# A change to a kernel

A Trainium2 kernel in raw Bass. Each change is traced through the code before it is run; then its result is given, and at the end why.

## The inputs

From the reference program:

~~~python
kernel_name = 'mk_adj_resnorm_d1_adj_r2_1f7e69'
_drawn_inputs = setup_inputs
def setup_inputs(seed: int=0):
    np.random.seed(seed)
    _w = jnp.asarray
    def _rec_inputs():
        import jax
        import jax.numpy as jnp
        _gk = jax.random.key(seed)
        x = -0.0001071 + 1.001 * jax.random.normal(jax.random.fold_in(_gk, 1), (8, 1500, 64), jnp.float32)
        _w = (1.0 + jnp.arange(1500, dtype=jnp.float32)) ** (-0.5)
        _w = _w / _w.mean()
        _pij = jnp.clip(0.0106667 * _w[:, None] * _w[None, :], 0.0, 1.0)
        _a = jax.random.uniform(jax.random.fold_in(_gk, 2), (8, 1500, 1500)) < _pij
        _af = _a.astype(jnp.float32)
        adj = _af
        return (x, adj)
    x, adj = _rec_inputs()
    def _L0_gnn_setup():
        import jax, jax.numpy as jnp
        import numpy as np
        B, N, F = (2, 1500, 64)
        H, OUT, ATT = (4, 16, 16)
        DENSITY = 0.01
        key = jax.random.key(seed)
        ks = jax.random.split(key, 6)
        h = jax.random.normal(ks[0], (B, N, F), dtype=jnp.float32)
        a = (jax.random.uniform(ks[1], (B, N, N)) < DENSITY).astype(jnp.float32)
        glorot = lambda k, shape: jax.random.uniform(k, shape, jnp.float32, -1.0, 1.0) * jnp.sqrt(6.0 / (shape[-2] + shape[-1]))
        kernel = glorot(ks[2], (H, F, OUT))
        attention_kernel = glorot(ks[3], (H, F, ATT))
        attention_kernel_2 = glorot(ks[4], (H, F, ATT))
        bias = jax.random.normal(ks[5], (1, 1, H, OUT), dtype=jnp.float32) * 0.01
        return {'h': h, 'a': a, 'kernel': kernel, 'attention_kernel': attention_kernel, 'attention_kernel_2': attention_kernel_2, 'bias': bias}
    _L0_gnn_all = _L0_gnn_setup()
    _L0_gnn_in = {k: v for k, v in _L0_gnn_all.items() if k in ('kernel', 'attention_kernel', 'attention_kernel_2', 'bias')}
    del _L0_gnn_all
    return {'x': x, 'adj': adj, 'L0_gnn_kernel': _L0_gnn_in['kernel'], 'L0_gnn_attention_kernel': _L0_gnn_in['attention_kernel'], 'L0_gnn_attention_kernel_2': _L0_gnn_in['attention_kernel_2'], 'L0_gnn_bias': _L0_gnn_in['bias']}
def setup_inputs(seed=0):
    import zlib
    import numpy as np
    out = dict(_drawn_inputs(seed))
    spreads = {}
    factors = {'L0_gnn_bias': 7.56}
    for name, (base, spread) in spreads.items():
        noise = np.random.default_rng([zlib.crc32(name.encode()), seed]).standard_normal(out[name].shape)
        drawn = base * np.exp(spread * noise) if base else spread * noise
        out[name] = jnp.asarray(drawn.astype(out[name].dtype))
    for name, factor in factors.items():
        out[name] = (out[name] * factor).astype(out[name].dtype)
    return out
~~~

## The kernel

This version passes the check below. Parts that the changes do not touch are left out, as marked.

~~~python
from contextlib import ExitStack
import concourse.bass as bass
from concourse import mybir
F32 = mybir.dt.float32
BF16 = mybir.dt.bfloat16
I32 = mybir.dt.int32
ALU = mybir.AluOpType
ACT = mybir.ActivationFunctionType
AX_X = mybir.AxisListType.X
P = 128
B, N, F, H, D = 8, 1500, 64, 4, 16
T = 125
NT = N // T
SJ = 4
# ... lines 15 to 22 stand in the diff
GAIN = 4.0
SCALE = 0.05
EPS = 1e-5
SELF_PART = (0, 0, 1, 1, 0, 2)
OTHER_PART = (0, 1, 0, 1, 2, 0)
# ... lines 28 to 34 stand in the diff
CONSTS = 13
STACK_DMAS = 2 * H * len(SELF_PART)
XT_ROUNDS = 2
# ... lines 38 to 47 stand in the diff
            return ctx.enter_context(nc.sbuf_tensor(name, shape, dt))
        def sem(name):
            return ctx.enter_context(nc.semaphore(name))
        w_proj = sb("w_proj", [F, 2 * HF], F32)
        w_val = sb("w_val", [F, HF], F32)
        bias_rep = sb("bias_rep", [P, HF], F32)
        ident = sb("ident", [P, P], F32)
        head_sum = sb("head_sum", [P, 2 * H], F32)
        x_sb = [sb(f"x_sb{p}", [P, NT, F], F32) for p in range(2)]
        xT = sb("xT", [F, N], F32)
        proj = sb("proj", [P, N], F32)
        rest = sb("rest", [P, N], F32)
        parts = [sb(f"part{k}", [P, N], BF16) for k in range(3)]
        self_st = [sb(f"self_st{p}", [KR, H, N], BF16) for p in range(2)]
        other_st = [sb(f"other_st{p}", [KR, H, NPAD], BF16) for p in range(2)]
        vals = [sb(f"vals{p}", [P, NT, H, OW], F32) for p in range(2)]
        stage = sb("stage", [P, SJ, N], F32)
        am1 = [sb(f"am1_{k}", [P, SJ, NPAD], BF16) for k in range(2)]
        shift = sb("shift", [P, H, NT, T], BF16)
        probs = sb("probs", [P, 3, H, W], F32)
        relu_dve = sb("relu_dve", [P, 2, W], F32)
# ... lines 69 to 72 left out
        yb = sb("yb", [P, SJ, HF], F32)
        sq = sb("sq", [P, SJ, HF], F32)
        mean = sb("mean", [P, SJ], F32)
        cent = [sb(f"cent{p}", [P, NT, HF], F32) for p in range(2)]
        var = sb("var", [P, NT], F32)
        rstd = sb("rstd", [P, NT], F32)
# ... lines 79 to 82 left out
        safe = [sb(f"safe{p}", [1, 1], I32) for p in range(2)]
# ... lines 84 to 88 left out
        numer = ctx.enter_context(nc.psum_tensor("numer", [P, 512], F32))
        misc = ctx.enter_context(nc.psum_tensor("misc", [P, 512], F32))
        weights_in = sem("weights_in")
        x_in = sem("x_in")
        stage_in = [sem(f"stage_in{j}") for j in range(SJ)]
        stage_free = sem("stage_free")
        consts = sem("consts")
        misc_full = sem("misc_full")
        misc_free = sem("misc_free")
        splits = sem("splits")
        stacks_in = sem("stacks_in")
        scored = sem("scored")
        half = sem("half")
        leaky_act = sem("leaky_act")
        leaky_dve = sem("leaky_dve")
        masked = sem("masked")
        expd = sem("expd")
        pv_done = sem("pv_done")
        numer_free = sem("numer_free")
        resid = sem("resid")
        squared = sem("squared")
        epi = sem("epi")
        mean_ready = sem("mean_ready")
        centered = sem("centered")
        newton = sem("newton")
        rstd_ready = sem("rstd_ready")
        normed = sem("normed")
# ... lines 116 to 119 left out
        safe_ready = sem("safe_ready")
        big_adj_in = sem("big_adj_in")
        big_scored = sem("big_scored")
        big_read = sem("big_read")
        big_max = sem("big_max")
        big_turned = sem("big_turned")
        big_parts = sem("big_parts")
        shift_in = sem("shift_in")
        shift_zeroed = sem("shift_zeroed")
# ... lines 129 to 137 stand in the diff
                sp.dma_start(x_sb[buf][0:T, :, :],
                             x[b, :, :].rearrange("(j p) f -> p j f", p=T)).then_inc(x_in, 16)
            def load_adj(b, tile, j):
# ... lines 141 to 148 stand in the diff
                                     parts[OTHER_PART[g]][HF + h * D:HF + (h + 1) * D, :]).then_inc(stacks_in, 16)
            sp.sem_inc(shift_zeroed, 16)
            sp.sem_inc(stored[0], 16)
            sp.sem_inc(stored[1], 16)
            load_x(0, 0)
            sp.dma_start(w_proj[:, 0:HF].rearrange("f (h d) -> f h d", h=H),
                         w_self.rearrange("h f d -> f h d")).then_inc(weights_in, 16)
            sp.dma_start(w_proj[:, HF:2 * HF].rearrange("f (h d) -> f h d", h=H),
                         w_other.rearrange("h f d -> f h d")).then_inc(weights_in, 16)
            sp.dma_start(w_val[:, :].rearrange("f (h d) -> f h d", h=H),
                         w_feat.rearrange("h f d -> f h d")).then_inc(weights_in, 16)
            sp.dma_start(bias_rep[:, :],
                         bias.rearrange("a b h d -> (a b) (h d)").broadcast_to([P, HF])).then_inc(weights_in, 16)
            for j in range(SJ):
                load_adj(0, j, j)
            sp.wait_ge(splits, SPLITS - 1)
            sp.wait_ge(consts, CONSTS)
# ... lines 166 to 212 stand in the diff
            pool.sem_inc(normed, 1)
            pool.memset(ident[:, :], 0.0).then_inc(consts, 1)
            pool.memset(head_sum[:, :], 1.0).then_inc(consts, 1)
            pool.memset(shift[:, :, :, :], 0.0).then_inc(consts, 1)
            for p in range(2):
                pool.memset(vals[p][:, :, :, :], 0.0).then_inc(consts, 1)
                pool.memset(other_st[p][:, :, N:NPAD], 0.0).then_inc(consts, 1)
# ... lines 220 to 223 left out
            pool.affine_select(out=head_sum[:, :], in_=head_sum[:, :], compare_op=ALU.is_ge, fill=0.0, base=0,
                               pattern=[[-D, 2 * H]], channel_multiplier=1).then_inc(consts, 1)
# ... lines 226 to 239 left out
            def convert(buf, j):
                pool.sem_inc(gate, 1)
                pool.tensor_scalar(am1[buf][0:T, j, 0:N], stage[0:T, j, :], -1.0, 1.0,
                                   ALU.add, ALU.mult).then_inc(stage_free, 1)
            def split(done):
                pool.sem_inc(gate, 1)
                pool.tensor_scalar(parts[0][:, :], proj[:, :], 1.0, 0.0, ALU.mult, ALU.add).then_inc(splits, 1)
                pool.wait_ge(splits, done + 1)
                pool.tensor_tensor(rest[:, :], proj[:, :], parts[0][:, :], ALU.subtract).then_inc(splits, 1)
                pool.wait_ge(splits, done + 2)
                pool.sem_inc(gate, 1)
                pool.tensor_scalar(parts[1][:, :], rest[:, :], 1.0, 0.0, ALU.mult, ALU.add).then_inc(splits, 1)
                pool.wait_ge(splits, done + 3)
                pool.tensor_tensor(rest[:, :], rest[:, :], parts[1][:, :], ALU.subtract).then_inc(splits, 1)
                pool.wait_ge(splits, done + 4)
                pool.sem_inc(gate, 1)
# ... lines 256 to 294 stand in the diff
            pe.wait_ge(consts, CONSTS)
            pe.wait_ge(weights_in, 64)
            def xT_round(buf, r, n):
                pe.wait_ge(misc_free, n)
                for k in range(3):
                    j = 6 * r + 2 * k
                    m = nc.tensor.transpose(misc[:, k * T:(k + 1) * T],
                                            x_sb[buf][0:T, j:j + 2, :].rearrange("p j f -> p (j f)"),
                                            ident[0:T, 0:T])
                m.then_inc(misc_full, 1)
            def proj_round(r, n):
                pe.wait_ge(misc_free, n)
# ... lines 307 to 324 left out
            def prep_round(buf, r, n, split_done):
                if r < XT_ROUNDS:
                    xT_round(buf, r, n)
                elif r < PROJ_ROUNDS:
                    proj_round(r - XT_ROUNDS, n)
                elif r < VALS_ROUNDS:
                    vals_round(r - PROJ_ROUNDS, n)
                else:
                    norms_round(r - VALS_ROUNDS, n, split_done)
            def out_round(n):
                pe.wait_ge(misc_free, n)
                for j in range(SJ):
                    m = nc.tensor.transpose(misc[0:T, j * P:(j + 1) * P], o_sb[:, j * T:(j + 1) * T], ident[:, :])
                m.then_inc(misc_full, 1)
# ... lines 339 to 454 stand in the diff
            dve.sem_inc(big_read, 1)
            dve.sem_inc(misc_free, 1)
            dve.sem_inc(numer_free, 1)
            dve.sem_inc(pv_done, 3)
            def take(buf, r, n, flags):
                dve.wait_ge(misc_full, n)
                if r < XT_ROUNDS:
# ... lines 462 to 465 left out
                    m.then_inc(misc_free, 1)
# ... lines 467 to 475 left out
                elif r == VALS_ROUNDS:
                    nc.vector.reduce_max(norm[0:T, 0:2 * H],
                                         misc[0:T, 0:NT * 2 * H].rearrange("p (c k) -> p k c", k=2 * H),
                                         axis=AX_X).then_inc(misc_free, 1)
                elif r == VALS_ROUNDS + 1:
                    nc.vector.reduce_max(norm_t[0:2 * H, 0:1], misc[0:2 * H, 0:P], axis=AX_X).then_inc(misc_free, 1)
                else:
                    nc.vector.reduce_max(flag_f[0:1, 0:1], misc[0:1, 0:H], axis=AX_X).then_inc(flag, 1)
                    nc.vector.reduce_max(flag_f[0:1, 1:2], misc[0:1, H:2 * H], axis=AX_X).then_inc(misc_free, 1)
                    dve.wait_ge(misc_free, n + 1)
                    dve.wait_ge(flag, flags + 1)
                    nc.vector.tensor_tensor(flag_f[0:1, 2:3], flag_f[0:1, 0:1], flag_f[0:1, 1:2],
                                            ALU.mult).then_inc(flag, 1)
                    dve.wait_ge(flag, flags + 2)
                    nc.vector.tensor_scalar(flag_f[0:1, 3:4], flag_f[0:1, 2:3], 1.0 / 16, SAFE * SAFE,
# ... lines 491 to 549 stand in the diff
                                            ALU.mult).then_inc(misc_free, 1)
                elif step == 4:
                    dve.wait_ge(misc_free, misc_n + 1)
                    nc.vector.tensor_tensor(ob[0:T, :, :], ob[0:T, :, :],
# ... lines 554 to 632 stand in the diff
    import concourse.bacc as _bacc
    from concourse import mybir as _mybir
    from concourse.bass_utils import run_bass_kernel_spmd as _run
    nc = _bacc.Bacc("TRN2", target_bir_lowering=False, num_devices=1)
    arrays, args = {}, []
# ... lines 638 to 641 left out
    out = nc.dram_tensor("out", (B, N, F), F32, kind="ExternalOutput").ap()
# ... lines 643 to 645 left out
~~~

## The check

Each version is built for the chip and then run in the instruction-level simulator with its race detector on. The run must end, and the outputs must be finite and agree with the reference within bounds. A version can fail by a data race, a semaphore race, a deadlock, NaN or inf, wrong values, a read of memory that it has not written, or a refusal by the build. The simulator fills memory that was never written with NaN and refuses most reads of bytes that still belong to an earlier tile.

## Change 1, to the kernel above

~~~diff
--- before.py
+++ after.py
@@ -15,8 +15,10 @@
 W = SJ * T
 NS = NT // SJ
 NPAD = 1536
-PAIRS = 2 * NT
-QB = NS * PAIRS
+UNITS = H * NT
+UB = NS * UNITS
+BANKS = 6
+LEAD = 4
 HF = H * D
 OW = 32
 BIG = 2.0 ** 100
@@ -28,7 +30,8 @@
 KR = D * len(SELF_PART)
 SAFE = 60.0
 ROOT_STEPS = 3
-NEWTON = NS + 2 + 3 * ROOT_STEPS
+ROOT = 3 + 3 * ROOT_STEPS
+NEWTON = NS + ROOT - 1
 SPLITS = 6
 MAXIMA = NT * H
 PARTS = 7
@@ -38,10 +41,15 @@
 PROJ_ROUNDS = XT_ROUNDS + NS
 VALS_ROUNDS = PROJ_ROUNDS + 2
 PREP_ROUNDS = VALS_ROUNDS + 3
-PREP_AT = [*range(4, 4 + 2 * VALS_ROUNDS, 2), 40, 43, 46]
-OUT_AT = [PAIRS * (s + 1) + 4 for s in range(NS - 1)]
-FINISH_AFTER = (2, 6, 7, 8, 9, 10, 11, 12, 18)
 ROUNDS = PREP_ROUNDS + NS
+PREP_AT = [26, 30, 34, 38, 42, 58, 62, 78, 82, 88]
+OUT_AT = 6
+FINISH_AT = (3, 9, 13, 15, 17, 19, 21, 23, 29)
+ROOT_AT = 33
+_USES = [n for _, n in sorted([(u, n) for n, u in enumerate(PREP_AT)] + [(UNITS * k + OUT_AT, -1 - k) for k in range(NS)])]
+PREP_PLACE = [1 + _USES.index(k) for k in range(PREP_ROUNDS)]
+OUT_PLACE = [1 + _USES.index(-1 - k) for k in range(NS)]
+OUT_PLACE_LAST = [1, 2, 3]
 def gat_layer(nc, x, adj, w_feat, w_self, w_other, bias, out):
     with ExitStack() as ctx:
         def sb(name, shape, dt):
@@ -129,9 +137,16 @@
         gate = sem("gate")
         stored = [sem(f"stored{p}") for p in range(2)]
         block = ctx.enter_context(nc.Block())
-        def at(i, par, per, n):
-            return i * (2 * per) + (par * per + n)
-        NEXT = lambda i, par: 2 * i + 1 if par == 0 else (2 * i + 2) % B
+        def at(b, per, n):
+            return b * per + n
+        def use(b, n):
+            return b * ROUNDS + (PREP_ROUNDS - 1 + n)
+        def batches(eng, batch):
+            batch(0, 0, first=True)
+            with eng.Fori(0, B // 2 - 1) as i:
+                batch(2 * i + 1, 1)
+                batch(2 * i + 2, 0)
+            batch(B - 1, 1, last=True)
         @block.sync
         def _(sp):
             def load_x(b, buf):
@@ -141,8 +156,8 @@
                 sp.dma_start(stage[0:T, j, :], adj[b, tile * T:(tile + 1) * T, :]).then_inc(stage_in[j], 16)
             def stack(buf):
                 for g in range(len(SELF_PART)):
+                    rows = slice(g * D, (g + 1) * D)
                     for h in range(H):
-                        rows = slice(g * D, (g + 1) * D)
                         sp.dma_start(self_st[buf][rows, h, :],
                                      parts[SELF_PART[g]][h * D:(h + 1) * D, :]).then_inc(stacks_in, 16)
                         sp.dma_start(other_st[buf][rows, h, 0:N],
@@ -166,47 +181,55 @@
             stack(0)
             def shift_rows(k):
                 return shift[T + k:T + k + 1, :, :, :].rearrange("p h j n -> p (h j) n")
-            def large_scores(i, par):
+            def large_scores(b):
                 with sp.Fori(0, NT) as t:
-                    sp.wait_ge(big_read, at(i, par, MAXIMA, 1) + t * H)
-                    sp.dma_start(rest[0:T, :], adj[2 * i + par, bass.ts(t, T), :]).then_inc(big_adj_in, 16)
-                sp.wait_ge(big_parts, at(i, par, PARTS, PARTS))
+                    sp.wait_ge(big_read, at(b, MAXIMA, 1) + t * H)
+                    sp.dma_start(rest[0:T, :], adj[b, bass.ts(t, T), :]).then_inc(big_adj_in, 16)
+                sp.wait_ge(big_parts, at(b, PARTS, PARTS))
                 for k in range(3):
                     sp.dma_start(shift_rows(k), max_part[k][:, :]).then_inc(shift_in, 16)
-            with sp.Fori(0, B // 2) as i:
-                for par in range(2):
-                    sp.wait_ge(safe_ready, at(i, par, 1, 1))
-                    sp.sem_inc(gate, 1)
-                    small = sp.value_load(safe[par][0:1, 0:1], min_val=0, max_val=1)
+            def store(b, par):
+                sp.wait_ge(normed, at(b, 1, 2))
+                sp.dma_start(out[b, :, :].rearrange("(j p) f -> p j f", p=T),
+                             cent[par][0:T, :, :]).then_inc(stored[par], 16)
+            def batch(b, par, first=False, last=False):
+                sp.wait_ge(safe_ready, at(b, 1, 1))
+                sp.sem_inc(gate, 1)
+                small = sp.value_load(safe[par][0:1, 0:1], min_val=0, max_val=1)
+                with sp.If(small == 0):
+                    large_scores(b)
+                with sp.Else():
+                    sp.sem_inc(big_adj_in, 16 * NT)
+                    sp.sem_inc(shift_in, 16 * 3)
+                for st in range(NS):
+                    if not (last and st == NS - 1):
+                        for j in range(SJ):
+                            sp.wait_ge(stage_free, at(b, NT, st * SJ + j + SJ + 1))
+                            if st == NS - 1:
+                                load_adj(b + 1, j, j)
+                            else:
+                                load_adj(b, (st + 1) * SJ + j, j)
+                    if st == 1:
+                        if not last:
+                            sp.wait_ge(resid, at(b, NS, 1))
+                            load_x(b + 1, 1 - par)
+                            sp.wait_ge(splits, at(b, SPLITS, 2 * SPLITS - 1))
+                            stack(1 - par)
+                        if not first:
+                            store(b - 1, 1 - par)
+                if last:
+                    store(b, par)
+                else:
                     with sp.If(small == 0):
-                        large_scores(i, par)
-                    with sp.Else():
-                        sp.sem_inc(big_adj_in, 16 * NT)
-                        sp.sem_inc(shift_in, 16 * 3)
-                    sp.wait_ge(resid, at(i, par, NS, 1))
-                    load_x(NEXT(i, par), 1 - par)
-                    for st in range(NS):
-                        last = st == NS - 1
-                        for j in range(SJ):
-                            sp.wait_ge(stage_free, at(i, par, NT, st * SJ + j + SJ + 1))
-                            load_adj(NEXT(i, par) if last else 2 * i + par, j if last else (st + 1) * SJ + j, j)
-                        if st == 1:
-                            sp.wait_ge(splits, at(i, par, SPLITS, 2 * SPLITS - 1))
-                            stack(1 - par)
-                    with sp.If(small == 0):
-                        sp.wait_ge(masked, at(i, par, QB, QB + 1))
+                        sp.wait_ge(masked, at(b, UB, UB + 1))
                         sp.dma_start(shift[T:P, :, :, :].rearrange("p h j n -> p (h j) n"),
                                      zero_row[0:3, :].unsqueeze(1).broadcast_to([3, MAXIMA, T])
                                      ).then_inc(shift_zeroed, 16)
                     with sp.Else():
                         sp.sem_inc(shift_zeroed, 16)
-                    sp.wait_ge(normed, at(i, par, 1, 2))
-                    sp.dma_start(out[2 * i + par, :, :].rearrange("(j p) f -> p j f", p=T),
-                                 cent[par][0:T, :, :]).then_inc(stored[par], 16)
+            batches(sp, batch)
             for p in range(2):
                 sp.wait_ge(stored[p], 16 * (B // 2) + 16)
-            sp.wait_ge(shift_zeroed, 16 * (B + 1))
-            sp.wait_ge(stacks_in, 16 * STACK_DMAS * (B + 1))
         @block.gpsimd
         def _(pool):
             pool.sem_inc(stage_free, SJ)
@@ -256,39 +279,44 @@
                 pool.tensor_scalar(parts[2][:, :], rest[:, :], 1.0, 0.0, ALU.mult, ALU.add).then_inc(splits, 1)
                 pool.wait_ge(splits, done + 5)
                 pool.tensor_tensor(rest[:, :], proj[:, :], proj[:, :], ALU.mult).then_inc(splits, 1)
-            def center(i, par, st):
-                rows = cent[par][0:T, st * SJ:(st + 1) * SJ, :]
-                pool.wait_ge(mean_ready, at(i, par, NS, st + 1))
+            def center(b, par, st):
+                buf = par if st >= 0 else 1 - par
+                rows = cent[buf][0:T, st % NS * SJ:(st % NS + 1) * SJ, :]
+                pool.wait_ge(mean_ready, at(b, NS, st + 1))
                 if st == 0:
-                    pool.wait_ge(stored[par], 16 * i + 16)
-                pool.tensor_tensor(rows, yb[0:T, :, :],
-                                   mean[0:T, :].unsqueeze(2).broadcast_to([T, SJ, HF]),
+                    pool.wait_ge(stored[par], (b - par) * 8 + 16)
+                pool.tensor_tensor(rows, yb[0:T, :, :], mean[0:T, :].unsqueeze(2).broadcast_to([T, SJ, HF]),
                                    ALU.subtract).then_inc(centered, 1)
-                pool.wait_ge(centered, at(i, par, NS, st + 1))
+                pool.wait_ge(centered, at(b, NS, st + 1))
                 pool.tensor_tensor(sq[0:T, :, :], rows, rows, ALU.mult).then_inc(squared, 1)
+            def scale_rows(b, par):
+                pool.wait_ge(rstd_ready, at(b, 1, 1))
+                pool.tensor_tensor(cent[par][0:T, :, :], cent[par][0:T, :, :],
+                                   rstd[0:T, :].unsqueeze(2).broadcast_to([T, NT, HF]), ALU.mult).then_inc(normed, 1)
             pool.wait_ge(misc_free, 1 + PROJ_ROUNDS)
             split(0)
             for j in range(SJ):
                 pool.wait_ge(stage_in[j], 16)
                 convert(0, j)
-            with pool.Fori(0, B // 2) as i:
-                for par in range(2):
-                    for st in range(NS):
-                        pool.wait_ge(masked, at(i, par, QB, st * PAIRS + 1))
+            def batch(b, par, first=False, last=False):
+                for st in range(NS):
+                    if not (last and st == NS - 1):
+                        pool.wait_ge(masked, at(b, UB, st * UNITS + 1))
                         for j in range(SJ):
-                            pool.wait_ge(stage_in[j], at(i, par, 16 * NS, 16 * (st + 2)))
+                            pool.wait_ge(stage_in[j], at(b, 16 * NS, 16 * (st + 2)))
                             convert((par * NS + st + 1) % 2, j)
-                        if st == 0:
-                            pool.wait_ge(misc_free, at(i, par, ROUNDS, PREP_ROUNDS + 1 + PROJ_ROUNDS))
-                            pool.wait_ge(stacks_in, at(i, par, 16 * STACK_DMAS, 16 * STACK_DMAS))
-                            split(at(i, par, SPLITS, SPLITS))
-                        else:
-                            center(i, par, st - 1)
-                    center(i, par, NS - 1)
-                    pool.wait_ge(rstd_ready, at(i, par, 1, 1))
-                    pool.tensor_tensor(cent[par][0:T, :, :], cent[par][0:T, :, :],
-                                       rstd[0:T, :].unsqueeze(2).broadcast_to([T, NT, HF]),
-                                       ALU.mult).then_inc(normed, 1)
+                    if not (first and st == 0):
+                        center(b, par, st - 1)
+                    if st == 0:
+                        if not last:
+                            pool.wait_ge(misc_free, use(b, PREP_PLACE[PROJ_ROUNDS - 1]) + 1)
+                            pool.wait_ge(stacks_in, at(b, 16 * STACK_DMAS, 16 * STACK_DMAS))
+                            split(at(b, SPLITS, SPLITS))
+                        if not first:
+                            scale_rows(b - 1, 1 - par)
+            batches(pool, batch)
+            center(B, 0, -1)
+            scale_rows(B - 1, 1)
         @block.tensor
         def _(pe):
             pe.sem_inc(masked, 1)
@@ -339,116 +367,109 @@
             pe.wait_ge(x_in, 16)
             for r in range(PREP_ROUNDS):
                 prep_round(0, r, r + 1, SPLITS)
-            def scores(q, par):
-                st, c, g = q // PAIRS, (q // 2) % NT, q % 2
-                for k in range(2):
-                    h = 2 * g + k
-                    m = nc.tensor.matmul(z[:, 2 * (q % 3) + k, 0:W], other_st[par][0:KR, h, c * T:c * T + P],
-                                         self_st[par][0:KR, h, st * W:(st + 1) * W], start=True, stop=False,
-                                         skip_group_check=True)
-                m.then_inc(scored, 1)
-            def masks(q, par):
-                st, c, g = q // PAIRS, (q // 2) % NT, q % 2
-                nc.tensor.matmul(z[:, 2 * (q % 3), 0:W], other_st[par][0:KR, 2 * g, c * T:c * T + P],
-                                 self_st[par][0:KR, 2 * g, st * W:(st + 1) * W], start=False, stop=True,
-                                 skip_group_check=True)
-                for k in range(2):
-                    for j in range(SJ):
-                        m = nc.tensor.matmul(z[:, 2 * (q % 3) + k, j * T:(j + 1) * T],
-                                             am1[(par * NS + st) % 2][:, j, c * T:c * T + P],
-                                             shift[:, 2 * g + k, st * SJ + j, :], start=False, stop=True,
-                                             skip_group_check=True)
+            def scores(u, b, par, again=False):
+                st, c, h = u // UNITS, (u // H) % NT, u % H
+                if not again:
+                    pe.wait_ge(expd, at(b, UB, u + 1))
+                m = nc.tensor.matmul(z[:, u % BANKS, 0:W], other_st[par][0:KR, h, c * T:c * T + P],
+                                     self_st[par][0:KR, h, st * W:(st + 1) * W], start=not again, stop=again,
+                                     skip_group_check=True)
+                if not again:
+                    m.then_inc(scored, 1)
+            def masks(u, b, par):
+                st, c, h = u // UNITS, (u // H) % NT, u % H
+                for j in range(SJ):
+                    m = nc.tensor.matmul(z[:, u % BANKS, j * T:(j + 1) * T],
+                                         am1[(par * NS + st) % 2][:, j, c * T:c * T + P],
+                                         shift[:, h, st * SJ + j, :], start=False, stop=True, skip_group_check=True)
                 m.then_inc(masked, 1)
-            def values(c, par, slot):
+            def values(t, b, par):
+                pe.wait_ge(expd, at(b, UB, H * (t + 1) + BANKS))
+                if t % NT == 0:
+                    pe.wait_ge(numer_free, at(b, NS, t // NT + 1))
                 for h in range(H):
-                    m = nc.tensor.matmul(numer[h * OW:(h + 1) * OW, 0:W], vals[par][0:T, c, h, :],
-                                         probs[0:T, slot, h, :], start=c == 0, stop=c == NT - 1,
+                    m = nc.tensor.matmul(numer[h * OW:(h + 1) * OW, 0:W], vals[par][0:T, t % NT, h, :],
+                                         probs[0:T, t % 3, h, :], start=t % NT == 0, stop=t % NT == NT - 1,
                                          skip_group_check=True)
                 m.then_inc(pv_done, 1)
-            def large_scores(i, par):
-                pe.wait_ge(expd, at(i, par, QB, 3))
+            def large_scores(b, par):
+                pe.wait_ge(expd, at(b, UB, BANKS))
                 pe.sem_inc(gate, 1)
                 with pe.Fori(0, NT) as t:
                     for h in range(H):
-                        pe.wait_ge(big_read, at(i, par, MAXIMA, h) + t * H)
+                        pe.wait_ge(big_read, at(b, MAXIMA, h) + t * H)
                         for k in range(NS):
                             m = nc.tensor.matmul(z[0:T, 3 * (h % 2) + k, 0:W],
                                                  self_st[par][0:KR, h, bass.ts(t, T)],
                                                  other_st[par][0:KR, h, k * W:(k + 1) * W], start=True, stop=True,
                                                  skip_group_check=True)
                         m.then_inc(big_scored, 1)
-                pe.wait_ge(big_parts, at(i, par, PARTS, 3))
+                pe.wait_ge(big_parts, at(b, PARTS, 3))
                 nc.tensor.transpose(z[:, 0, 0:P], row_max[:, :], ident[:, :]).then_inc(big_turned, 1)
-                pe.wait_ge(big_parts, at(i, par, PARTS, PARTS))
+                pe.wait_ge(big_parts, at(b, PARTS, PARTS))
+            def batch(b, par, first=False, last=False):
+                pe.wait_ge(stacks_in, at(b, 16 * STACK_DMAS, 16 * STACK_DMAS))
+                pe.wait_ge(safe_ready, at(b, 1, 1))
+                pe.sem_inc(gate, 1)
+                small = pe.value_load(safe[par][0:1, 0:1], min_val=0, max_val=1)
+                with pe.If(small == 0):
+                    large_scores(b, par)
+                with pe.Else():
+                    pe.sem_inc(big_scored, MAXIMA)
+                    pe.sem_inc(big_turned, 1)
+                for u in range(LEAD):
+                    scores(u, b, par)
+                for u in range(UB):
+                    if u == 0:
+                        pe.wait_ge(shift_in, at(b, 48, 48))
+                        pe.wait_ge(shift_zeroed, at(b, 16, 16))
+                    if u % UNITS == 0:
+                        pe.wait_ge(stage_free, at(b, NT, SJ + SJ * (u // UNITS + 1)))
+                    if u % 2 == 0:
+                        pe.wait_ge(leaky_act, at(b, UB // 2, u // 2 + 1))
+                        scores(u, b, par, again=True)
+                    else:
+                        pe.wait_ge(leaky_dve, at(b, UB // 2, u // 2 + 1))
+                    masks(u, b, par)
+                    if u + LEAD < UB:
+                        scores(u + LEAD, b, par)
+                    if u % H == 1:
+                        if u > H:
+                            values(u // H - 1, b, par)
+                        elif not first:
+                            values(NS * NT - 1, b - 1, 1 - par)
+                    if u in PREP_AT and not last:
+                        n = PREP_AT.index(u)
+                        if n == 0:
+                            pe.wait_ge(x_in, at(b, 16, 32))
+                        prep_round(1 - par, n, use(b, PREP_PLACE[n]), at(b, SPLITS, 2 * SPLITS))
+                    if u % UNITS == OUT_AT and not (first and u == OUT_AT):
+                        k = u // UNITS
+                        pe.wait_ge(numer_free, at(b, NS, k + 1))
+                        out_round(use(b, (OUT_PLACE_LAST if last else OUT_PLACE)[k]))
             pe.wait_ge(shift_ready, 1)
-            with pe.Fori(0, B // 2) as i:
-                for par in range(2):
-                    pe.wait_ge(stacks_in, at(i, par, 16 * STACK_DMAS, 16 * STACK_DMAS))
-                    pe.wait_ge(safe_ready, at(i, par, 1, 1))
-                    pe.sem_inc(gate, 1)
-                    small = pe.value_load(safe[par][0:1, 0:1], min_val=0, max_val=1)
-                    with pe.If(small == 0):
-                        large_scores(i, par)
-                    with pe.Else():
-                        pe.sem_inc(big_scored, MAXIMA)
-                        pe.sem_inc(big_turned, 1)
-                    prep, epilogues = 0, 0
-                    for q in range(2):
-                        pe.wait_ge(expd, at(i, par, QB, q + 1))
-                        scores(q, par)
-                    for q in range(QB):
-                        st, c, g = q // PAIRS, (q // 2) % NT, q % 2
-                        if q == 0:
-                            pe.wait_ge(shift_in, at(i, par, 48, 48))
-                            pe.wait_ge(shift_zeroed, at(i, par, 16, 16))
-                        if q % PAIRS == 0:
-                            pe.wait_ge(stage_free, at(i, par, NT, SJ + SJ * (st + 1)))
-                        pe.wait_ge(leaky_act, at(i, par, QB, q + 1))
-                        pe.wait_ge(leaky_dve, at(i, par, QB, q + 1))
-                        masks(q, par)
-                        if q + 2 < QB:
-                            pe.wait_ge(expd, at(i, par, QB, q + 3))
-                            scores(q + 2, par)
-                        if g == 1 and q > 1:
-                            t = q // 2 - 1
-                            pe.wait_ge(expd, at(i, par, QB, q + 2))
-                            if t % NT == 0:
-                                pe.wait_ge(numer_free, at(i, par, NS, t // NT + 1))
-                            values(t % NT, par, t % 3)
-                        if q in PREP_AT:
-                            if prep == 0:
-                                pe.wait_ge(x_in, at(i, par, 16, 32))
-                            prep_round(1 - par, prep, at(i, par, ROUNDS, PREP_ROUNDS + prep + epilogues + 1),
-                                       at(i, par, SPLITS, 2 * SPLITS))
-                            prep += 1
-                        if q in OUT_AT:
-                            pe.wait_ge(numer_free, at(i, par, NS, epilogues + 2))
-                            out_round(at(i, par, ROUNDS, PREP_ROUNDS + prep + epilogues + 1))
-                            epilogues += 1
-                    pe.wait_ge(expd, at(i, par, QB, QB + 3))
-                    values(NT - 1, par, (NS * NT - 1) % 3)
-                    pe.wait_ge(numer_free, at(i, par, NS, NS + 1))
-                    out_round(at(i, par, ROUNDS, PREP_ROUNDS + ROUNDS))
+            batches(pe, batch)
+            values(NS * NT - 1, B - 1, 1)
+            pe.wait_ge(numer_free, at(B, NS, 1))
+            out_round(use(B - 1, NS + 1))
         @block.scalar
         def _(act):
-            act.sem_inc(expd, 3)
-            def leaky(q):
-                bank = z[0:T, 2 * (q % 3), 0:W]
+            act.sem_inc(expd, BANKS)
+            def relu(u, b):
+                bank = z[0:T, u % BANKS, 0:W]
+                act.wait_ge(scored, at(b, UB, u + 1))
                 nc.scalar.activation(bank, bank, ACT.Relu, scale=GAIN).then_inc(leaky_act, 1)
-            with act.Fori(0, B // 2) as i:
-                for par in range(2):
-                    act.wait_ge(scored, at(i, par, QB, 1))
-                    leaky(0)
-                    for q in range(QB):
-                        if q + 1 < QB:
-                            act.wait_ge(scored, at(i, par, QB, q + 2))
-                            leaky(q + 1)
-                        act.wait_ge(masked, at(i, par, QB, q + 2))
-                        if q % 2 == 0:
-                            act.wait_ge(pv_done, at(i, par, NS * NT, q // 2 + 1))
-                        nc.scalar.activation(probs[0:T, (q // 2) % 3, 2 * (q % 2):2 * (q % 2) + 2, :],
-                                             z[0:T, 2 * (q % 3):2 * (q % 3) + 2, 0:W], ACT.Exp,
-                                             scale=SCALE).then_inc(expd, 1)
+            def batch(b, par, first=False, last=False):
+                relu(0, b)
+                for u in range(UB):
+                    if u % 2 == 0 and u + 2 < UB:
+                        relu(u + 2, b)
+                    act.wait_ge(masked, at(b, UB, u + 2))
+                    if u % H == 0:
+                        act.wait_ge(pv_done, at(b, NS * NT, u // H + 1))
+                    nc.scalar.activation(probs[0:T, (u // H) % 3, u % H, :], z[0:T, u % BANKS, 0:W], ACT.Exp,
+                                         scale=SCALE).then_inc(expd, 1)
+            batches(act, batch)
         @block.vector
         def _(dve):
             dve.sem_inc(resid, 1)
@@ -491,59 +512,59 @@
                                             ALU.mult, ALU.is_le).then_inc(flag, 1)
                     dve.wait_ge(flag, flags + 3)
                     nc.vector.tensor_copy(safe[buf][0:1, 0:1], flag_f[0:1, 3:4]).then_inc(safe_ready, 1)
-            def large_scores(i, par):
+            def large_scores(b):
                 with dve.Fori(0, NT) as t:
-                    dve.wait_ge(big_adj_in, at(i, par, 16 * NT, 16) + t * 16)
+                    dve.wait_ge(big_adj_in, at(b, 16 * NT, 16) + t * 16)
                     nc.vector.tensor_scalar(rest[0:T, :], rest[0:T, :], -1.0, BIG,
                                             ALU.add, ALU.mult).then_inc(big_max, 1)
                     for h in range(H):
-                        dve.wait_ge(big_max, at(i, par, MAXIMA + NT, h + 1) + t * (H + 1))
-                        dve.wait_ge(big_scored, at(i, par, MAXIMA, h + 1) + t * H)
+                        dve.wait_ge(big_max, at(b, MAXIMA + NT, h + 1) + t * (H + 1))
+                        dve.wait_ge(big_scored, at(b, MAXIMA, h + 1) + t * H)
                         nc.vector.tensor_tensor(proj[0:T, :].rearrange("p (k n) -> p k n", k=NS),
                                                 z[0:T, 3 * (h % 2):3 * (h % 2) + 3, 0:W],
                                                 rest[0:T, :].rearrange("p (k n) -> p k n", k=NS),
                                                 ALU.add).then_inc(big_read, 1)
-                        dve.wait_ge(big_read, at(i, par, MAXIMA, h + 2) + t * H)
+                        dve.wait_ge(big_read, at(b, MAXIMA, h + 2) + t * H)
                         nc.vector.reduce_max(row_max[0:T, bass.ds(h * NT + t, 1)], proj[0:T, :],
                                              axis=AX_X).then_inc(big_max, 1)
                 mx, tmp = row_max[0:T, 0:MAXIMA], row_tmp[0:T, 0:MAXIMA]
-                dve.wait_ge(big_max, at(i, par, MAXIMA + NT, MAXIMA + NT))
+                dve.wait_ge(big_max, at(b, MAXIMA + NT, MAXIMA + NT))
                 nc.vector.tensor_scalar(tmp, mx, -BIG / 1024, None, ALU.is_gt).then_inc(big_parts, 1)
-                dve.wait_ge(big_parts, at(i, par, PARTS, 1))
+                dve.wait_ge(big_parts, at(b, PARTS, 1))
                 nc.vector.scalar_tensor_tensor(tmp, mx, -1.0, tmp, ALU.mult, ALU.mult).then_inc(big_parts, 1)
-                dve.wait_ge(big_parts, at(i, par, PARTS, 2))
+                dve.wait_ge(big_parts, at(b, PARTS, 2))
                 nc.vector.scalar_tensor_tensor(mx, tmp, 1.0 + GAIN, tmp, ALU.mult, ALU.min).then_inc(big_parts, 1)
-                dve.wait_ge(big_turned, at(i, par, 1, 1))
+                dve.wait_ge(big_turned, at(b, 1, 1))
                 turned, left = z[0:MAXIMA, 0, 0:T], row_tmp[0:MAXIMA, 0:T]
                 nc.vector.tensor_copy(max_part[0][:, :], turned).then_inc(big_parts, 1)
-                dve.wait_ge(big_parts, at(i, par, PARTS, 4))
+                dve.wait_ge(big_parts, at(b, PARTS, 4))
                 nc.vector.tensor_tensor(left, turned, max_part[0][:, :], ALU.subtract).then_inc(big_parts, 1)
-                dve.wait_ge(big_parts, at(i, par, PARTS, 5))
+                dve.wait_ge(big_parts, at(b, PARTS, 5))
                 nc.vector.tensor_copy(max_part[1][:, :], left).then_inc(big_parts, 1)
-                dve.wait_ge(big_parts, at(i, par, PARTS, 6))
+                dve.wait_ge(big_parts, at(b, PARTS, 6))
                 nc.vector.tensor_tensor(max_part[2][:, :], left, max_part[1][:, :],
                                         ALU.subtract).then_inc(big_parts, 1)
-            def leaky(q, i, par):
-                bank = z[0:T, 2 * (q % 3) + 1, 0:W]
-                dve.wait_ge(scored, at(i, par, QB, q + 1))
-                nc.vector.tensor_scalar(relu_dve[0:T, q % 2, :], bank, 0.0, GAIN,
+            def leaky(u, b):
+                bank, v = z[0:T, u % BANKS, 0:W], u // 2
+                dve.wait_ge(scored, at(b, UB, u + 1))
+                nc.vector.tensor_scalar(relu_dve[0:T, v % 2, :], bank, 0.0, GAIN,
                                         ALU.max, ALU.mult).then_inc(half, 1)
-                dve.wait_ge(half, at(i, par, QB, q + 1))
-                nc.vector.tensor_tensor(bank, bank, relu_dve[0:T, q % 2, :],
-                                        ALU.add).then_inc(leaky_dve, 1)
-            def finish(step, st, i, par, misc_n):
+                dve.wait_ge(half, at(b, UB // 2, v + 1))
+                nc.vector.tensor_tensor(bank, bank, relu_dve[0:T, v % 2, :], ALU.add).then_inc(leaky_dve, 1)
+            def finish(step, st, b, par, misc_n):
+                buf, t0 = par if st >= 0 else 1 - par, st % NS * SJ
                 summed = misc[0:T, 0:SJ * P].rearrange("p (j c) -> p j c", c=OW)
                 if step == 0:
-                    dve.wait_ge(pv_done, at(i, par, NS * NT, (st + 1) * NT + 3))
+                    dve.wait_ge(pv_done, at(b, NS * NT, (st + 1) * NT + 3))
                     nc.vector.tensor_copy(o_sb[:, :], numer[:, 0:W]).then_inc(numer_free, 1)
                 elif step == 1:
                     dve.wait_ge(misc_full, misc_n)
                     nc.vector.tensor_scalar(den[0:T, :], summed[:, :, D], 1e-30, None, ALU.max).then_inc(epi, 1)
                 elif step == 2:
-                    dve.wait_ge(epi, at(i, par, 4 * NS, 4 * st + 1))
+                    dve.wait_ge(epi, at(b, 4 * NS, 4 * st + 1))
                     nc.vector.reciprocal(rden[0:T, :], den[0:T, :]).then_inc(epi, 1)
                 elif step == 3:
-                    dve.wait_ge(epi, at(i, par, 4 * NS, 4 * st + 2))
+                    dve.wait_ge(epi, at(b, 4 * NS, 4 * st + 2))
                     nc.vector.tensor_tensor(ob[0:T, :, :].rearrange("p j (h d) -> p (j h) d", d=D),
                                             summed[:, :, 0:D],
                                             rden[0:T, :].unsqueeze(2).broadcast_to([T, SJ * H, D]),
@@ -554,79 +575,70 @@
                                             bias_rep[0:T, :].unsqueeze(1).broadcast_to([T, SJ, HF]),
                                             ALU.add).then_inc(epi, 1)
                 elif step == 5:
-                    dve.wait_ge(epi, at(i, par, 4 * NS, 4 * st + 3))
+                    dve.wait_ge(epi, at(b, 4 * NS, 4 * st + 3))
                     nc.vector.scalar_tensor_tensor(yb[0:T, :, :], ob[0:T, :, :], 0.0,
-                                                   x_sb[par][0:T, st * SJ:(st + 1) * SJ, :], ALU.max,
+                                                   x_sb[buf][0:T, t0:t0 + SJ, :], ALU.max,
                                                    ALU.add).then_inc(resid, 1)
                 elif step == 6:
-                    dve.wait_ge(resid, at(i, par, NS, st + 2))
+                    dve.wait_ge(resid, at(b, NS, st + 2))
                     nc.vector.reduce_sum(mean[0:T, :], yb[0:T, :, :], axis=AX_X).then_inc(epi, 1)
                 elif step == 7:
-                    dve.wait_ge(epi, at(i, par, 4 * NS, 4 * st + 4))
+                    dve.wait_ge(epi, at(b, 4 * NS, 4 * st + 4))
                     nc.vector.tensor_scalar(mean[0:T, :], mean[0:T, :], 1.0 / HF, None,
                                             ALU.mult).then_inc(mean_ready, 1)
                 elif step == 8:
-                    dve.wait_ge(squared, at(i, par, NS, st + 1))
-                    nc.vector.reduce_sum(var[0:T, st * SJ:(st + 1) * SJ], sq[0:T, :, :],
+                    dve.wait_ge(squared, at(b, NS, st + 1))
+                    nc.vector.reduce_sum(var[0:T, t0:t0 + SJ], sq[0:T, :, :],
                                          axis=AX_X).then_inc(newton, 1)
-            def inverse_root(i, par):
-                n = [NS]
-                def before():
-                    dve.wait_ge(newton, at(i, par, NEWTON, n[0]))
-                    n[0] += 1
+            def inverse_root(step, b):
                 v, y, t = var[0:T, :], rstd[0:T, :], nwt[0:T, :]
-                before()
-                nc.vector.tensor_scalar(v, v, 1.0 / HF, EPS, ALU.mult, ALU.add).then_inc(newton, 1)
-                before()
-                dve.wait_ge(normed, at(i, par, 1, 1))
-                nc.vector.tensor_scalar(t.bitcast(I32), v.bitcast(I32), 1, None,
-                                        ALU.logical_shift_right).then_inc(newton, 1)
-                before()
-                nc.vector.tensor_scalar(y.bitcast(I32), t.bitcast(I32), -1.0, float(0x5F3759DF),
-                                        ALU.mult, ALU.add).then_inc(newton, 1)
-                for step in range(ROOT_STEPS):
-                    before()
+                dve.wait_ge(newton, at(b, NEWTON, NS + step))
+                if step == 0:
+                    nc.vector.tensor_scalar(v, v, 1.0 / HF, EPS, ALU.mult, ALU.add).then_inc(newton, 1)
+                elif step == 1:
+                    nc.vector.tensor_scalar(t.bitcast(I32), v.bitcast(I32), 1, None,
+                                            ALU.logical_shift_right).then_inc(newton, 1)
+                elif step == 2:
+                    dve.wait_ge(normed, at(b, 1, 1))
+                    nc.vector.tensor_scalar(y.bitcast(I32), t.bitcast(I32), -1.0, float(0x5F3759DF),
+                                            ALU.mult, ALU.add).then_inc(newton, 1)
+                elif step % 3 == 0:
                     nc.vector.tensor_tensor(t, y, y, ALU.mult).then_inc(newton, 1)
-                    before()
+                elif step % 3 == 1:
                     nc.vector.scalar_tensor_tensor(t, t, -0.5, v, ALU.mult, ALU.mult).then_inc(newton, 1)
-                    before()
+                else:
                     nc.vector.scalar_tensor_tensor(y, t, 1.5, y, ALU.add, ALU.mult
-                                                   ).then_inc(*((rstd_ready, 1) if step == ROOT_STEPS - 1
-                                                                else (newton, 1)))
-                assert n[0] == NEWTON + 1
+                                                   ).then_inc(rstd_ready if step == ROOT - 1 else newton, 1)
             dve.wait_ge(consts, CONSTS)
             dve.wait_ge(pads, 4)
             for r in range(PREP_ROUNDS):
                 take(0, r, r + 1, 0)
-            with dve.Fori(0, B // 2) as i:
-                for par in range(2):
-                    dve.wait_ge(safe_ready, at(i, par, 1, 1))
-                    dve.sem_inc(gate, 1)
-                    small = dve.value_load(safe[par][0:1, 0:1], min_val=0, max_val=1)
-                    with dve.If(small == 0):
-                        large_scores(i, par)
-                    with dve.Else():
-                        dve.sem_inc(big_read, MAXIMA)
-                        dve.sem_inc(big_max, MAXIMA + NT)
-                        dve.sem_inc(big_parts, PARTS)
-                    prep, epilogues = 0, 0
-                    for q in range(QB):
-                        leaky(q, i, par)
-                        if q - 1 in PREP_AT:
-                            take(1 - par, prep, at(i, par, ROUNDS, PREP_ROUNDS + prep + epilogues + 1),
-                                 at(i, par, 3, 3))
-                            prep += 1
-                        if q - 2 in OUT_AT:
-                            epilogues += 1
-                            late = prep + epilogues
-                        for step, dq in enumerate(FINISH_AFTER):
-                            st = (q - dq) // PAIRS - 1
-                            if q >= PAIRS + 1 and (q - dq) % PAIRS == 0 and 0 <= st < NS - 1:
-                                finish(step, st, i, par,
-                                       at(i, par, ROUNDS, PREP_ROUNDS + late) if step else None)
-                    for step in range(9):
-                        finish(step, NS - 1, i, par, at(i, par, ROUNDS, PREP_ROUNDS + ROUNDS))
-                    inverse_root(i, par)
+            def batch(b, par, first=False, last=False):
+                dve.wait_ge(safe_ready, at(b, 1, 1))
+                dve.sem_inc(gate, 1)
+                small = dve.value_load(safe[par][0:1, 0:1], min_val=0, max_val=1)
+                with dve.If(small == 0):
+                    large_scores(b)
+                with dve.Else():
+                    dve.sem_inc(big_read, MAXIMA)
+                    dve.sem_inc(big_max, MAXIMA + NT)
+                    dve.sem_inc(big_parts, PARTS)
+                for u in range(1, UB, 2):
+                    leaky(u, b)
+                    if u - 3 in PREP_AT and not last:
+                        n = PREP_AT.index(u - 3)
+                        take(1 - par, n, use(b, PREP_PLACE[n]), at(b, 3, 3))
+                    k = u // UNITS
+                    if u % UNITS in FINISH_AT and not (first and k == 0):
+                        finish(FINISH_AT.index(u % UNITS), k - 1, b, par,
+                               use(b, (OUT_PLACE_LAST if last else OUT_PLACE)[k]))
+                    if u - ROOT_AT in range(0, 2 * ROOT, 2) and not first:
+                        inverse_root((u - ROOT_AT) // 2, b - 1)
+            batches(dve, batch)
+            for step in range(len(FINISH_AT)):
+                finish(step, -1, B, 0, use(B - 1, NS + 1))
+            for step in range(ROOT):
+                inverse_root(step, B - 1)
 _INS = ["x", "adj", "L0_gnn_kernel", "L0_gnn_attention_kernel", "L0_gnn_attention_kernel_2", "L0_gnn_bias"]
 def kernel(**inputs):
     import numpy as _np
~~~

### Trace

1. The hunks, in order.
 - Constants: `UNITS`=48, `UB`=144, `BANKS`=6, `LEAD`=4, `ROOT`=12, `NEWTON`=14. New tables `PREP_AT`, `OUT_AT`=6, `FINISH_AT`, `ROOT_AT`=33, with places derived from the `misc` uses.
 - Helpers: `at(b, per, n)`, `use(b, n)`, `batches` (batch 0 and batch 7 outside the loop).
 - SP: loads, stacks and stores reordered; `store(b - 1)` moved into the next batch; the closing waits on `shift_zeroed` and `stacks_in` dropped.
 - GpSimd: `center` of the last third and `scale_rows` moved one batch later.
 - TensorE: one head per unit, bank `u % 6`; `scores(..., again=True)` on even units; `values`, prep and out rounds placed by `u`.
 - ScalarE: relu of even units, one Exp per unit.
 - VectorE: leaky of odd units; takes, finishes and root steps placed by `u`; a tail after the last batch.

2. Do the z banks recycle safely? `act.sem_inc(expd, BANKS)` starts `expd` at 6, and `scores(u)` waits for 144b+u+1. For u=6, b=0 that is 7, so Exp of unit 0 has completed. UB=144 is a multiple of 6, so the next batch also starts on bank 0. Exp(u) waits `masked` ≥ u+2, and `masked` starts at 1, so masks 0..u are complete. Closed.

3. Is the accumulation right? An even unit is relu'd in place with 4·, then `again` adds z with start=False; an odd unit gets z + 4·max(z,0) from VectorE. Both give the same sum, and masks add on top. The Trainium skill's PSUM page says ScalarE and VectorE writes leave the written bits alone, so the bits set by the start=True matmul still make the later ones add. `leaky_act` and `leaky_dve` each count 72 per batch, matching `UB // 2`. Closed.

4. Stage and mask buffers. `stage_free` is 4, then 8 after the first four converts. SP at st=0, j=0 waits for 5; at st=2, j=3 for 12b+16, reached by the group 2 converts that GpSimd makes at st=1. `stage_in[j]` at st=2 needs 48b+64, that is four loads for b=0: one before the batches, then st=0, 1 and 2. Closed. The overwritten `am1` belongs to third st-1, and `masked` ≥ 144b+48·st+1 says it is finished.

5. Numbering of `misc` rounds. Sorting by u gives: out 6, prep 26, 30, 34, 38, 42, out 54, prep 58, 62, 78, 82, 88, out 102. Thus `PREP_PLACE` = 2,3,4,5,6,8,9,10,11,12 and `OUT_PLACE` = 1,7,13. `use(b, n)` = 13b+9+n. The prologue uses rounds 1..10; batch 0 skips place 1 and begins with use(0,2)=11. Batch 1 starts at use(1,1)=23, after use(0,13)=22. In the last batch, places 1, 2, 3 precede the tail's 4. The numbers are consecutive.

6. Who frees `misc`? It is one bank. `dve.sem_inc(misc_free, 1)` makes round 1 legal, and `pe.wait_ge(misc_free, n)` means rounds 1..n-1 were freed. A take frees its round; an out round is freed only by finish step 3, whose multiply ends in `.then_inc(misc_free, 1)`. So both queues must serve the rounds in one order.

7. First trips in batch 0. TensorE issues prep at 26, 30, 34, 38, 42 with rounds 11..15. VectorE takes when `u - 3 in PREP_AT`, at 29, 33, 37, 41, 45. The next prep finds the preceding round taken at the VectorE unit just before it needs the bank: round 12 at TensorE u=30 waits `misc_free` ≥ 12, given at VectorE u=29. TensorE's progress to u=30 gives VectorE the scores up to unit 33 (LEAD=4), so no cycle. After u=45 `misc_free` is 16.

8. The middle of batch 0. `values(11)` issues at TensorE u=49; finish step 0 at VectorE u=51 waits `pv_done` ≥ 15 = 3+12, then increments `numer_free` to 2. TensorE at u=54 waits `numer_free` ≥ 2, and `out_round(use(0,7)=16)` waits `misc_free` ≥ 16: met. It raises `misc_full` to 16. VectorE at u=57 is step 1, waiting `misc_full` ≥ 16: met.

9. Question: who frees round 16 before the next prep? TensorE at u=58 is `PREP_AT` index 5, so r=5 goes to `vals_round(0, 17)`. Its body is left out. It is handed n, as are its neighbours; the printed `xT_round`, `proj_round` and `out_round` begin with `pe.wait_ge(misc_free, n)`, and the single bank needs that guard. It therefore waits for `misc_free` ≥ 17, while the value is 16 until step 3 runs.

10. When does step 3 run? `FINISH_AT` = (3, 9, 13, 15, ...), so index 3 is 15, and for k=1 it is u=63. What does VectorE do earlier? At u=59 only `leaky`. At u=61: `leaky(61)` needs scored 62, that is scores(61), issued by TensorE at u=57, already past. Next, 61-3=58 is in `PREP_AT`, and not last, so `take(1, 5, 17, ...)` begins with `dve.wait_ge(misc_full, n)`, n=17. `misc_full` is 16, and its 17th increment is the prep round held at TensorE u=58.

11. Can anything break that? `misc_free` is raised only by VectorE in the printed lines; the finishing step 2 at u=61 and step 3 at u=63 both stand after the take in program order. The Trainium skill gives VectorE a strict FIFO queue, and TensorE reorders only weight loads. TensorE waits for VectorE u=63, VectorE at u=61 waits for TensorE u=58. ScalarE, GpSimd and SP post neither semaphore. The cycle depends on no timing.

12. Other places, briefly. `stored[par]` target 8(b-par)+16 matches one store per two batches. Root steps at odd u from 33 to 55 follow finish step 8 at 29. `load_x` is protected by `resid` ≥ 3b+1. No earlier race shows up in batch 0 before unit 58: its `x_sb[1]` and `cent` accesses are first uses or semaphore-guarded.

13. Weighing: the banks, counters and handoffs count correctly, but the second out round of batch 0 is freed two units after a take that needs the following round. This occurs on every schedule and before any output of consequence. The one unseen line is the guard in `vals_round`; without it the bank would be overwritten unguarded, which would be a race instead. The forecast is a hang.

Verdict before the run: it deadlocks (chance of passing: 4 in 100).

### Result

The version deadlocked.

~~~text
DeadlockException: Deadlock detected!
simulate(): machine quiescent with 54 timeline(s) still parked — deadlock:
  core 0 I-10813: parked on SemWait { wait: SyncWait { sync_type: semaphore, id: 108, ant_name: Some("misc_full"), wait_mode: sem_ge_imm, wait_value: Some(17), wait_reg: None }, receive_overhead_ns: 7 }
  core 0 I-1873: parked on SemWait { wait: SyncWait { sync_type: semaphore, id: 109, ant_name: Some("misc_free"), wait_mode: sem_ge_imm, wait_value: Some(17), wait_reg: None }, receive_overhead_ns: 29 }
[cut]
~~~

## Trying a fix

Steps 9 to 11 found it: `misc_full` 17 is VectorE's take at unit 61, `misc_free` 17 TensorE's prep at 58. The prep must stand at 60 or later for `scores(63)`, and its take after step 3 at 63. Hence 62, and the next at 66.

~~~diff
--- before.py
+++ after.py
@@ -43,5 +43,5 @@
 PREP_ROUNDS = VALS_ROUNDS + 3
 ROUNDS = PREP_ROUNDS + NS
-PREP_AT = [26, 30, 34, 38, 42, 58, 62, 78, 82, 88]
+PREP_AT = [26, 30, 34, 38, 42, 62, 66, 78, 82, 88]
 OUT_AT = 6
 FINISH_AT = (3, 9, 13, 15, 17, 19, 21, 23, 29)
~~~

The takes move to units 65 and 69, behind step 3 at 63. TensorE at 62 has already issued scores up to 66, so VectorE can reach 63. The sorted order, and so every place number, is unchanged. Out rounds at 6 and 102 have no prep before their step 3. The remaining risk is a later race or a count that the early hang hid, above all at batch boundaries. Chance of passing: 82 in 100.

The patched version passed the check.

The patched version passed in the simulator; it was not run on a chip. One bound in the try is put wrongly: in a unit `scores(u + LEAD, b, par)` stands before the prep, so `scores(63)` asks only for a prep at 59 or later. It becomes 60 because VectorE visits only odd units and takes at `u - 3`, so a prep must stand at an even unit; 62 is still the first that puts the take after step 3. The patch cures the cycle: both value rounds remain in batch 0's middle third, four units later, and no wait is added or removed. One Head per unit, the six banks and the batch overlap stay as the change made them. The printed lines show no other place where a take stands before the step 3 that it needs.

## Why change 1 failed

Rule, from the code: `misc` is one PSUM tensor whose rounds are released in number order, so an out round must be released before VectorE waits for a later round.

Before the change the program order kept this: out at q=28, its step 3 at q=32 and the next prep at q=40, so no prep fell between.

VectorE's take before step 3 is in the printed code; TensorE's wait is in the left-out body of `vals_round`, and the message shows it parked. No other printed engine raises either semaphore, so a chip would hang too (not run).

The trace in hindsight. The forecast was right by the real cause; steps 9 to 11 decided it, and their numbers hold on recount.

Step 13 is false in "the second out round of batch 0": `not (first and u == OUT_AT)` skips the one at u=6, so the round at 54 is the first one issued in that batch. The cycle is unaffected.

Step 9 rested on the left-out body of `vals_round`. The message settles that: TensorE's wait did park, so step 13's alternative of an unguarded overwrite did not occur. The trace named no second fault, and the patched version leaves the other checked lines alone.

To carry over. When a change reschedules rounds of one shared PSUM bank by unit index, list each round's issue unit and release unit on both engines, and check that, on the engine that releases the rounds, no wait for a later round stands before the release of an earlier one.
